# A change to a kernel

A Trainium2 kernel in Tile for eight cores. Each change is traced through the code before it is run; then its result is given, and at the end why.

## The inputs

From the reference program:

~~~python
kernel_name = 'mk_adj_ffn_d1_adj_r2_c822c0'
~~~

The reference program's inputs, by name, type and shape, before any split over the cores:

~~~text
x: bfloat16 [128, 128, 128]
adj: bfloat16 [128, 128, 128]
L0_gnn_W_rel: bfloat16 [128, 128]
L0_gnn_b_rel: bfloat16 [128]
L0_gnn_W_root: bfloat16 [128, 128]
L0_gnn_ln_gamma: bfloat16 [128]
L0_gnn_ln_beta: bfloat16 [128]
L0_ffn_Wg: bfloat16 [128, 8]
L0_ffn_bg: bfloat16 [8]
L0_ffn_W1: bfloat16 [8, 128, 256]
L0_ffn_b1: bfloat16 [8, 256]
L0_ffn_W2: bfloat16 [8, 256, 128]
L0_ffn_b2: bfloat16 [8, 128]
~~~

## The kernel

This version passes the check below. Lines that stand in the diff are not repeated here, as marked.

~~~python
from concourse import mybir
import concourse.bass as bass
from concourse.masks import make_identity
from concourse.libnrt import (
    PhysicalAddress,
    get_dma_mask_from_physical,
    logical_to_physical_core_id,
)
BF = mybir.dt.bfloat16
F32 = mybir.dt.float32
ALU = mybir.AluOpType
ACTF = mybir.ActivationFunctionType
ENG = mybir.EngineType
EPS = 1e-5
CADD = 0.25
BSC = 1.0 / (128 * CADD)
# ... lines 17 to 57 stand in the diff
class Plan:
    def __init__(self, slots):
        self.tasks, self.order, self.soft, self.slots = {}, [], [], slots
    def at(self, name, time):
        self.tasks[name] = dict(opts={}, fixed=time)
    def add(self, name, opts, fn, deps=(), alloc=None, free=None, lat=0, also=()):
        assert all(d in self.tasks for d in deps), (name, deps)
        self.tasks[name] = dict(opts=opts, fn=fn, deps=list(deps), alloc=alloc, free=free, lat=lat, also=dict(also))
        self.order.append(name)
    def link(self, a, b, w):
        self.soft.append((a, b, w))
    def run(self, filler):
        left = set(self.order)
        for item in ORDER.split():
            e, n = item.split(":")
            if n[0] == "~":
                filler(int(n[1:]))
                continue
            left.remove(n)
            t = self.tasks[n]
            if len(t["opts"]) > 1:
                t["fn"](e)
            else:
                t["fn"]()
        assert not left, left
def input_shard_spec():
    ax = ("core_a", "core_b", "hbm")
    return {"x": (ax, None, None), "adj": (ax, None, None)}
def kernel(tc, ins, outs):
    nc = tc.nc
    x, adj, out = ins["x"][:, :, :], ins["adj"][:, :, :], outs[0][:, :, :]
    from contextlib import ExitStack
    with ExitStack() as st:
        st.enter_context(tc.manual_schedule(engines={ENG.PE, ENG.Activation, ENG.DVE, ENG.Pool, ENG.SP}))
        const = st.enter_context(tc.sbuf_pool(name="const", bufs=1))
        work = st.enter_context(tc.sbuf_pool(name="work", bufs=5))
        xpool = st.enter_context(tc.sbuf_pool(name="xp", bufs=3))
        hpool = st.enter_context(tc.sbuf_pool(name="hp", bufs=4))
        pph = st.enter_context(tc.psum_pool(name="pph", bufs=2))
# ... lines 97 to 113 stand in the diff
        make_identity(nc, ident[:])
        warm = const.tile([128, 2], F32, name="warm")
        nc.vector.memset(warm[:], 0.0)
        nc.scalar.activation(warm[:, 0:1], warm[:, 1:2], ACTF.Gelu)
        mhalf = const.tile([128, 8], F32, name="mhalf")
# ... lines 119 to 125 stand in the diff
        cen = const.tile([128, 128], BF, name="cen")
        nc.vector.tensor_scalar(cen[:], ident[:], -1.0 / 128, None, op0=ALU.add)
        S = Plan({"pm": 3, "pph": 2, "ppo": 1, "hp": 4})
# ... lines 129 to 155 stand in the diff
        wc = const.tile([128, 256], BF, name="wc")
# ... lines 157 to 163 stand in the diff
        stage = {c: nc.dram_tensor(f"stage{c}", [SZ[c] * 128 * 128], BF, kind="Internal") for c in STAGED}
# ... lines 165 to 171 stand in the diff
            nc.tensor.matmul(p[:, 0:1], lhsT=rows[:, 0], rhs=one[:], start=True, stop=False)
            nc.tensor.matmul(p[:, 1:2], lhsT=rows[:, 1], rhs=one[:], start=False, stop=True)
        S.add("gbT", {PE: 120}, f, ["r0", "r1"], alloc="pm")
        S.add("gbf", {DVE: 67}, lambda: nc.vector.tensor_copy(gbf[:], P["gb"][:, 0:2]), ["gbT"], free="pm")
        S.add("wrg", {DVE: 196}, lambda: nc.vector.tensor_scalar(wrg[:], wr[:], gbf[:, 0:1], None, op0=ALU.mult), ["gbf", "wr0", "wr1"])
        S.add("bbc", {DVE: 163}, lambda: nc.vector.tensor_scalar(bbc[:], ones[:], gbf[:, 1:2], None, op0=ALU.mult), ["gbf"])
        def f():
# ... lines 179 to 185 stand in the diff
        def f():
            nc.gpsimd.memset(perm[:], 0.0)
            for b in range(2):
                for j in range(2):
                    nc.gpsimd.tensor_copy(perm[:, b, j, 64 * b:64 * b + 64], ident[:, j::2])
        S.add("perm", {POOL: 1400}, f, ["ident"])
# ... lines 192 to 212 stand in the diff
                nc.scalar.activation(dst[:, j], src[:, j], ACTF.Identity, scale=scale[:, j:j + 1], bias=bias[:, j:j + 1])
            else:
                engs[e].tensor_scalar(dst[:, j], src[:, j], scale[:, j:j + 1], bias[:, j:j + 1], op0=ALU.mult, op1=ALU.add)
        def front(c):
            n, X = SZ[c], f"{c}."
            xs, xc = xin[:, sl(c)], x1[:, sl(c)]
            W = lambda shape, dt, name: work.tile(shape, dt, name=name)
# ... lines 220 to 231 stand in the diff
                    nc.vector.bn_stats(t[a][:, q:q + 2].rearrange("p j s -> p (j s)"), src[:, q:q + 2].rearrange("p j d -> p d j"))
            S.add(X + "st1", {DVE: 170 * n}, lambda: stats(xs, "a"), [f"x{c}"])
            def f():
                t["vv"] = W([128, 2, n], F32, "vv")
                t["sc"] = W([128, 2, n], F32, "sc")
                nc.gpsimd.tensor_scalar(t["vv"][:, 0], t["a"][:, :, 2], (1.0 + EPS) / 128, EPS * EPS, op0=ALU.mult, op1=ALU.add)
                nc.gpsimd.tensor_tensor(t["sc"][:, 0], t["vv"][:, 0], mhalf[:, 0:n], op=ALU.pow)
            S.add(X + "pw2", {POOL: po2 + 230}, f, [X + "st1"])
            def f():
                nc.gpsimd.tensor_scalar(t["vv"][:, 1], t["a"][:, :, 2], 1.0 / 128, EPS, op0=ALU.mult, op1=ALU.add)
                nc.gpsimd.tensor_tensor(t["sc"][:, 1], t["vv"][:, 1], mhalf[:, 0:n], op=ALU.pow)
            S.add(X + "pw1", {POOL: po2 + 230}, f, [X + "pw2"])
            def f(e):
                t["sb"] = W([128, 2, n], F32, "sb")
                t["xh"] = W([128, n, 128], BF, "xh")
                engs[e].tensor_tensor(t["sb"][:, 0], t["a"][:, :, 1], t["sc"][:, 0], op=ALU.mult)
                engs[e].tensor_scalar(t["sb"][:, 0], t["sb"][:, 0], -1.0, CADD, op0=ALU.mult, op1=ALU.add)
            S.add(X + "sb0", {DVE: 250, POOL: 430}, f, [X + "pw2"])
            for j in range(n):
                S.add(X + f"xh{j}", {DVE: 223, POOL: 421, ACT: 400}, lambda e, j=j: lnrow(e, t["xh"], xs, j, t["sc"][:, 0], t["sb"][:, 0]), [X + "sb0"])
            def f(e):
                t["s1p"] = W([128, n], F32, "s1p")
                t["res"] = W([128, n, 128], F32, "res")
                engs[e].tensor_scalar(t["s1p"][:], t["sc"][:, 1], 1.0, None, op0=ALU.add)
                if e == DVE:
                    nc.vector.scalar_tensor_tensor(t["sb"][:, 1], t["a"][:, :, 1], -1.0, t["sc"][:, 1], op0=ALU.mult, op1=ALU.mult)
                else:
                    nc.gpsimd.tensor_tensor(t["sb"][:, 1], t["a"][:, :, 1], t["sc"][:, 1], op=ALU.mult)
                    nc.gpsimd.tensor_scalar(t["sb"][:, 1], t["sb"][:, 1], -1.0, None, op0=ALU.mult)
            S.add(X + "sb1", {DVE: 144, POOL: 560}, f, [X + "pw1", X + "sb0"])
            for j in range(n):
                S.add(X + f"res{j}", {POOL: 421, DVE: 256, ACT: 400}, lambda e, j=j: lnrow(e, t["res"], xs, j, t["s1p"], t["sb"][:, 1]), [X + "sb1"])
            for q in range((n + 1) // 2):
                w = min(2, n - 2 * q)
                def f(q=q, w=w):
                    if q == 0:
                        t["u"] = W([128, n, 2, 128], BF, "u")
                    p = t["pu", q] = pm.tile([128, 2, 2, 128], F32, name="pm")
# ... lines 270 to 276 stand in the diff
            def f():
                p = t["pb"] = pm.tile([128, n, 128], F32, name="pm")
                for j in range(n):
                    nc.tensor.matmul(p[:, j], lhsT=t["u"][:, j, 0], rhs=wc[:, 0:128], start=(j == 0), stop=False)
                    nc.tensor.matmul(p[:, j], lhsT=t["u"][:, j, 1], rhs=wc[:, 128:256], start=False, stop=(j == n - 1))
            S.add(X + "pb", {PE: 140 * n}, f, [X + f"u{q}" for q in range((n + 1) // 2)] + ["wc"], alloc="pm")
            S.add(X + "x1", {DVE: 66 + 134 * n}, lambda: nc.vector.scalar_tensor_tensor(xc, t["pb"][:], 0.0, t["res"][:], op0=ALU.max, op1=ALU.add),
                  [X + "pb"] + [X + f"res{j}" for j in range(n)], free="pm")
            S.add(X + "st2", {DVE: 170 * n + 60}, lambda: stats(xc, "b"), [X + "x1"])
            def f():
                t["ve"] = W([128, n], F32, "ve")
                t["rs"] = W([128, n], F32, "rs")
                nc.gpsimd.tensor_scalar(t["ve"][:], t["b"][:, :, 2], 1.0 / 128, EPS, op0=ALU.mult, op1=ALU.add)
                nc.gpsimd.tensor_tensor(t["rs"][:], t["ve"][:], mhalf[:, 0:n], op=ALU.pow)
            S.add(X + "pw3", {POOL: po2 + 230}, f, [X + "st2"])
            def f(e):
                t["rb"] = W([128, n], F32, "rb")
                t["xf"] = W([128, n, 128], BF, "xf")
                engs[e].tensor_tensor(t["rb"][:], t["b"][:, :, 1], t["rs"][:], op=ALU.mult)
                engs[e].tensor_scalar(t["rb"][:], t["rb"][:], -1.0, CADD, op0=ALU.mult, op1=ALU.add)
            S.add(X + "rb", {DVE: 250, POOL: 430}, f, [X + "pw3"])
            for j in range(n):
                S.add(X + f"xf{j}", {DVE: 256, POOL: 421, ACT: 400}, lambda e, j=j: lnrow(e, t["xf"], xc, j, t["rs"], t["rb"]), [X + "rb"])
            def f():
                p = t["pt"] = pm.tile([128, n, 128], BF, name="pm")
                for j in range(n):
                    nc.tensor.transpose(p[:, j], t["xf"][:, j], ident[:])
            S.add(X + "pt", {PE: 70 * n}, f, [X + f"xf{j}" for j in range(n)], alloc="pm")
            def f(e):
                t["xT"] = W([128, n, 128], BF, "xT")
                (nc.scalar.copy if e == ACT else nc.vector.tensor_copy)(t["xT"][:], t["pt"][:])
            S.add(X + "xT", {ACT: small, DVE: 66 * n + 66}, f, [X + "pt"], free="pm")
            def f():
                p = t["pg"] = pm.tile([128, n, 8], F32, name="pm")
                for j in range(n):
                    nc.tensor.matmul(p[:, j], lhsT=t["xT"][:, j], rhs=wgh[:], start=(j == 0), stop=False)
                    nc.tensor.matmul(p[:, j], lhsT=t["xT"][:, j], rhs=wgl[:], start=False, stop=(j == n - 1))
            S.add(X + "pg", {PE: 60 * n}, f, [X + "xT", "wgs"], alloc="pm")
            def f():
                t["sg"] = W([128, n, 8], F32, "sg")
                nc.vector.tensor_copy(t["sg"][:], t["pg"][:])
                t8 = W([128, n, 8], F32, "t8")
                for j in range(n):
                    nc.vector.max(t8[:, j], t["sg"][:, j])
                t["m"] = W([128, n, 8], BF, "m")
                nc.vector.tensor_tensor(t["m"][:], t["sg"][:], t8[:, :, 1:2].to_broadcast([128, n, 8]), op=ALU.is_ge)
            S.add(X + "m", {DVE: 77 * n + 400}, f, [X + "pg"], free="pm")
            def f():
                p = t["pmt"] = pm.tile([8, n, 128], BF, name="pm")
                for j in range(n):
                    nc.tensor.transpose(p[:, j], t["m"][:, j], ident[:])
            S.add(X + "pmt", {PE: 70 * n}, f, [X + "m"], alloc="pm")
            def f(e):
                t["mT"] = W([8, n, 128], BF, "mT")
                (nc.scalar.copy if e == ACT else nc.vector.tensor_copy)(t["mT"][:], t["pmt"][:])
            S.add(X + "mT", {DVE: 66 * n + 66, ACT: small}, f, [X + "pmt"], free="pm")
            if c in PE_MASK:
                for g in range(2):
                    def f(g=g):
                        if g == 0:
                            t["xe"] = xpool.tile([128, 8, n, 128], BF, name="xe")
                        p = t["pe", g] = pph.tile([128, 4, n, 128], F32, name="ph")
                        for e in range(4):
                            for j in range(n):
                                nc.tensor.matmul(
                                    p[:, e, j], lhsT=t["m"][:, j, 4 * g + e:4 * g + e + 1].to_broadcast([128, 128]), rhs=ident[:],
                                    start=(e % 2 == 0 and j == 0), stop=(e % 2 == 1 and j == n - 1),
                                )
                    S.add(X + f"pe{g}", {PE: 280 * n}, (lambda f: lambda: f())(f), [X + "m"] + ([X + f"pe{g - 1}"] if g else []), alloc="pph")
                    for e in range(0, 4, 2):
                        def f(e=e, g=g):
                            nc.vector.tensor_tensor(t["xe"][:, 4 * g + e:4 * g + e + 2], t["xT"][:].unsqueeze(1).to_broadcast([128, 2, n, 128]),
                                                    t["pe", g][:, e:e + 2], op=ALU.mult)
                        S.add(X + f"xe{(4 * g + e) // 2}", {DVE: 66 + 268 * n}, (lambda f: lambda: f())(f), [X + f"pe{g}"] + ([X + f"xe{2 * g}"] if e else []),
                              free="pph" if e == 2 else None)
            else:
                for e in range(8):
                    def f(e=e):
                        if "mbc" not in t:
                            t["mbc"] = xpool.tile([128, 8, n, 128], BF, name="mbc")
                            t["xe"] = xpool.tile([128, 8, n, 128], BF, name="xe")
                        nc.sync.dma_start(
                            out=t["mbc"][:, e].rearrange("p j t -> p (j t)"),
                            in_=t["mT"][e:e + 1].rearrange("p j t -> p (j t)").unsqueeze(1).to_broadcast([1, 128, n * 128]),
                        )
                    S.add(X + f"mb{e}", {SP: 555}, (lambda f: lambda: f())(f), [X + "mT"], lat=1600)
                for g in range(4):
                    def f(e, g=g):
                        engs[e].tensor_tensor(t["xe"][:, 2 * g:2 * g + 2], t["xT"][:].unsqueeze(1).to_broadcast([128, 2, n, 128]),
                                              t["mbc"][:, 2 * g:2 * g + 2], op=ALU.mult)
                    S.add(X + f"xe{g}", {DVE: 66 + 134 * n, POOL: 200 + 480 * n}, (lambda f: lambda e: f(e))(f), [X + f"mb{2 * g}", X + f"mb{2 * g + 1}"])
        def ffn(c):
            n, X = SZ[c], f"{c}."
            t = P[c]
# ... lines 371 to 391 stand in the diff
                S.add(X + f"G{e}", {ACT: 52 + 213 * n}, (lambda f: lambda: f())(f), [X + f"W1{e}"], alloc="hp", free="pph")
                def f(e=e):
# ... lines 394 to 405 stand in the diff
            S.add(X + "fin", {DVE: 66 + 134 * n},
                  lambda: nc.vector.tensor_tensor(outsb[:, sl(c)], t["po"][:], x1[:, sl(c)], op=ALU.add), [X + "W27"], free="ppo")
        orr = out.rearrange("(r b) n d -> n r b d", r=8)
        och = out.rearrange("(r b) n d -> r (b n d)", r=8)
        E = 128 * 128
        def store(c):
            nc.sync.dma_start(out=stage[c][:].rearrange("(b n d) -> n b d", n=128, d=128), in_=outsb[:, sl(c)])
        def send(cc, c):
            n = SZ[c]
            for arm in tc.SwitchCoreId([ENG.Pool, ENG.SP], n=256):
# ... lines 416 to 433 stand in the diff
                else:
                    to = PhysicalAddress.from_phys(pd)
                    if c in STAGED:
                        src = stage[c][:].rearrange("(p f) -> p f", p=128)
                    else:
                        src = outsb[:, sl(c)].rearrange("p j d -> p (j d)")
                    cc.remote_dma(
                        piece(r), src, remote_sem=cc.sems[c], pid=to.pnc, routing_id=to.rid,
                        dma_engine_mask=get_dma_mask_from_physical(arm.pa.phys, pd),
                    )
        for c in range(NCH):
            front(c)
        for c in range(NCH):
            ffn(c)
        seq = [(c, e) for c in range(NCH) for e in range(8)]
        for (c, e), (c2, e2) in zip(seq, seq[1:]):
            w = 1290 * SZ[c] // 4
# ... lines 451 to 466 stand in the diff
                wm["p"] = pph.tile([128, 2, 512], F32, name="ph")
            for _ in range(k):
                nc.tensor.matmul(wm["p"][:, 0, 0:128], lhsT=ones[:], rhs=ones[:], start=True, stop=True)
        S.run(filler)
        cm.__exit__(None, None, None)
~~~

## The check

Each version is built for the chip and then run in the instruction-level simulator with its race detector on. The run must end, and the outputs must be finite and agree with the reference within bounds. A version can fail by a data race, a semaphore race, a deadlock, NaN or inf, wrong values, a read of memory that it has not written, or a refusal by the build. The simulator fills memory that was never written with NaN and refuses most reads of bytes that still belong to an earlier tile. Tile gives a tile its slot at its first write; tiles of one tag take their slots in the order in which the code first writes them, while other ready work may be reordered; a deadlock over slots is found when the kernel is built. The race detector takes semaphore waits and drains, with what follows from them, as order. Queue order serves between TensorE's matmuls and transposes, except in the row-tile case below; on another engine it does not order a compute instruction's write after an earlier compute instruction's read, whatever the distance. It also counts as data races, when nothing orders them, two engines on one PSUM bank and 32-partition quadrant, reads included; two matmuls from different row tiles of one tiling mode into one bank and quadrant; and two Pool instructions in which different Q7 cores both read or both write the same 16 partitions, the cores being counted from each operand's start partition. A wait on an engine's compute instruction covers its earlier compute instructions. Most reads of SBUF or PSUM bytes last written under another tensor's name are refused, padding included.

## Change 1, to the kernel above

~~~diff
--- before.py
+++ after.py
@@ -17,41 +17,41 @@
 NB = 16
 SZ = [2, 4, 4, 4, 2]
 ORDER = """
-POOL:perm DVE:0.st1 POOL:0.pw2 PE:~22 PE:gbT POOL:0.pw1 DVE:0.sb0 PE:~2 PE:0.at DVE:0.xh0 DVE:gbf ACT:0.xh1
-DVE:wrg DVE:0.adjT DVE:1.st1 POOL:0.sb1 PE:~4 PE:0.pu0 ACT:0.res0 POOL:0.res1 DVE:bbc POOL:1.pw2 ACT:0.u0 PE:~5
-PE:wcm ACT:wc POOL:1.pw1 PE:~8 PE:0.pb DVE:1.sb0 PE:1.at DVE:1.xh0 DVE:0.x1 ACT:1.xh1 PE:w1m3 DVE:1.adjT
-ACT:1.xh3 DVE:1.sb1 POOL:1.xh2 PE:1.pu0 DVE:1.res3 ACT:w1c3 PE:wgm DVE:0.st2 POOL:1.res0 ACT:1.u0 PE:~3
-PE:1.pu1 DVE:1.res2 POOL:1.res1 DVE:2.st1 POOL:0.pw3 PE:~2 PE:w1m1 ACT:1.u1 DVE:wgs PE:1.pb POOL:2.pw2 ACT:w1c1
-DVE:0.rb DVE:0.xf1 PE:2.at DVE:1.x1 ACT:0.xf0 PE:w1m0 ACT:2.adjT POOL:2.pw1 DVE:1.st2 PE:0.pt PE:w1m2 ACT:w1c0
-DVE:2.sb0 ACT:0.xT PE:3.at DVE:2.xh1 ACT:w1c2 PE:0.pg POOL:1.pw3 DVE:2.xh0 DVE:2.xh3 DVE:2.xh2 ACT:3.adjT PE:~5
-PE:2.pu0 DVE:0.m PE:~2 PE:2.pu1 ACT:2.u0 POOL:open DVE:3.st1 PE:4.at ACT:2.u1 PE:0.pe0 DVE:1.rb ACT:4.adjT
-PE:0.pe1 DVE:1.xf1 ACT:1.xf2 DVE:0.xe0 PE:0.pmt ACT:1.xf0 PE:2.pb POOL:1.xf3 DVE:0.xe2 ACT:0.mT POOL:3.pw2
-PE:1.pt DVE:0.xe3 PE:0.b2 ACT:1.xT DVE:0.xe1 PE:0.W10 POOL:3.sb0 PE:1.pg ACT:0.G0 DVE:2.sb1 POOL:3.pw1 PE:0.W11
-DVE:3.xh1 DVE:1.m ACT:2.res1 PE:0.W12 PE:0.W20 ACT:2.res3 DVE:3.xh0 PE:1.pmt ACT:0.G1 DVE:3.xh2 POOL:2.res2
-PE:3.pu0 DVE:2.res0 ACT:0.G2 DVE:1.mT POOL:3.xh3 PE:0.W13 PE:0.W21 DVE:3.sb1 ACT:3.u0 SP:1.mb1 DVE:3.res3
-PE:3.pu1 DVE:2.x1 POOL:3.res2 PE:0.W22 ACT:0.G3 SP:1.mb0 POOL:3.res1 PE:0.W14 DVE:3.res0 ACT:3.u1 PE:0.W15
-SP:1.mb2 DVE:2.st2 PE:0.W23 ACT:0.G4 PE:3.pb SP:1.mb6 ACT:0.G5 DVE:4.st1 POOL:2.pw3 PE:0.W16 SP:1.mb3 DVE:3.x1
-PE:0.W24 ACT:0.G6 PE:0.W25 SP:1.mb4 PE:0.W17 DVE:1.xe0 PE:0.W26 POOL:2.rb SP:1.mb7 ACT:0.G7 DVE:3.st2
-POOL:2.xf3 PE:1.W10 ACT:2.xf2 SP:1.mb5 POOL:2.xf0 PE:1.W11 DVE:2.xf1 ACT:1.G0 POOL:4.pw2 DVE:1.xe1 PE:2.pt
-PE:0.W27 DVE:2.xT ACT:1.G1 POOL:4.pw1 PE:1.W12 DVE:4.sb0 DVE:4.xh1 PE:2.pg DVE:1.xe2 ACT:1.G2 POOL:4.xh0
-PE:1.W13 DVE:2.m POOL:4.sb1 PE:4.pu0 ACT:1.G3 PE:1.W14 POOL:3.pw3 DVE:4.res1 DVE:4.res0 PE:2.pmt DVE:0.fin
-ACT:4.u0 PE:1.W15 DVE:2.mT SP:store0 DVE:3.rb PE:1.b2 SP:2.mb1 DVE:3.xf2 PE:4.pb ACT:3.xf1 DVE:1.xe3 POOL:3.xf3
-PE:1.W20 SP:2.mb0 ACT:3.xf0 DVE:4.x1 PE:1.W21 ACT:1.G5 SP:2.mb4 DVE:4.st2 PE:3.pt SP:2.mb3 DVE:4.x1b POOL:4.pw3
-PE:1.W22 ACT:1.G4 DVE:3.xT SP:2.mb5 PE:1.W16 DVE:2.xe0 POOL:4.rb SP:2.mb6 PE:3.pg ACT:1.G6 PE:1.W17 POOL:4.xf1
-SP:2.mb7 DVE:3.m POOL:4.xf0 PE:1.W23 SP:2.mb2 PE:4.pt ACT:1.G7 PE:1.W24 DVE:2.xe2 POOL:send0 PE:3.pmt DVE:4.xT
-PE:2.W10 DVE:3.mT PE:2.W11 DVE:2.xe3 ACT:2.G0 PE:1.W25 DVE:2.xe1 PE:1.W26 ACT:2.G1 PE:1.W27 PE:2.W12 DVE:1.fin
-SP:3.mb3 PE:2.W13 ACT:2.G2 SP:3.mb2 PE:2.b2 SP:3.mb1 PE:4.pg PE:2.W20 ACT:2.G3 DVE:4.m SP:3.mb0 PE:2.W14
-SP:3.mb7 PE:2.W21 ACT:2.G4 DVE:3.xe1 SP:3.mb6 PE:2.W15 SP:3.mb5 PE:2.W22 ACT:2.G5 DVE:3.xe0 PE:2.W16 SP:store1
-SP:3.mb4 PE:4.pmt PE:2.W23 ACT:2.G6 DVE:4.mT DVE:3.xe3 SP:4.mb6 PE:2.W24 PE:2.W17 SP:4.mb3 PE:3.W10 SP:4.mb5
-ACT:2.G7 DVE:3.xe2 PE:2.W25 SP:4.mb7 PE:2.W26 ACT:3.G0 POOL:send1 PE:2.W27 PE:3.W11 DVE:2.fin PE:3.W12 ACT:3.G1
-DVE:4.xe3 PE:3.b2 PE:3.W20 ACT:3.G2 PE:3.W13 PE:3.W21 SP:store2 ACT:3.G3 PE:3.W14 SP:4.mb0 PE:3.W22 SP:4.mb2
-ACT:3.G4 PE:3.W15 SP:4.mb1 PE:3.W23 SP:4.mb4 ACT:3.G5 PE:3.W16 POOL:send2 PE:3.W24 DVE:4.xe1 ACT:3.G6 PE:3.W17
-DVE:4.xe0 PE:3.W25 DVE:4.xe2 ACT:3.G7 PE:4.W10 PE:3.W26 ACT:4.G0 PE:3.W27 PE:4.W11 DVE:3.fin PE:4.W12 ACT:4.G1
-PE:4.b2 POOL:send3 ACT:4.G2 PE:4.W13 PE:4.W14 ACT:4.G3 PE:4.W20 PE:4.W21 ACT:4.G4 PE:4.W15 PE:4.W22 ACT:4.G5
-PE:4.W16 PE:4.W23 ACT:4.G6 PE:4.W17 PE:4.W24 ACT:4.G7 PE:4.W25 PE:4.W26 PE:4.W27 ACT:4.fin POOL:send4
+POOL:perm DVE:0.st1 POOL:0.pw2 PE:~25 PE:gbT POOL:0.pw1 DVE:0.sb0 DVE:0.xh0 DVE:gbf ACT:0.xh1 DVE:wrg DVE:bbc
+PE:~10 PE:0.pu0 DVE:0.sb1 DVE:1.st1 ACT:0.res0 POOL:0.res1 PE:wcm ACT:0.u0 POOL:1.pw2 ACT:wc PE:~9 PE:0.pb
+PE:~3 PE:w1b DVE:0.x1 POOL:1.sb0 PE:wgm DVE:0.st2 PE:w1m1 POOL:1.pw1 DVE:1.xh3 ACT:1.xh0 PE:w1m0 DVE:wgs
+ACT:w1c1 DVE:1.xh1 DVE:1.xh2 PE:1.pu0 DVE:2.st1 POOL:0.pw3 PE:1.pu1 ACT:1.u0 DVE:1.sb1 DVE:1.res1 ACT:1.u1
+POOL:2.pw2 DVE:1.res3 DVE:0.rb ACT:1.res2 PE:~17 PE:1.pb DVE:0.xf0 ACT:w1c0 DVE:1.res0 DVE:0.xf1 POOL:2.pw1
+DVE:2.sb0 PE:~6 PE:0.pt DVE:2.xh2 DVE:2.xh0 ACT:2.xh3 DVE:1.x1 ACT:2.xh1 ACT:0.xT PE:~16 PE:2.pu0 DVE:1.st2
+POOL:2.sb1 PE:0.pg PE:2.pu1 ACT:2.res2 POOL:2.res3 DVE:0.m POOL:1.pw3 ACT:2.u0 DVE:4.st1 ACT:2.res1 PE:~11
+PE:0.pmt PE:0.pe0 DVE:3.st1 ACT:2.u1 POOL:1.rb PE:0.pe1 ACT:0.mT DVE:0.xe0 ACT:2.res0 POOL:1.xf1 PE:0.b2
+PE:2.pb DVE:0.xe1 ACT:1.xf2 POOL:open ACT:1.xf0 DVE:0.xe2 PE:0.W10 ACT:1.xf3 ACT:0.G0 DVE:0.xe3 PE:1.pt
+POOL:3.pw2 PE:0.W11 DVE:2.x1 ACT:1.xT PE:0.W20 ACT:0.G1 PE:1.pg DVE:2.st2 PE:0.W12 POOL:3.sb0 PE:0.W13 ACT:0.G2
+DVE:1.m PE:0.W21 POOL:3.xh3 ACT:0.G3 POOL:2.pw3 PE:0.W14 DVE:3.xh0 PE:1.pmt DVE:3.xh1 ACT:3.xh2 PE:0.W15
+DVE:1.mT ACT:0.G4 PE:3.pu0 PE:3.pu1 POOL:4.pw2 SP:1.mb1 DVE:2.rb ACT:3.u0 PE:0.W16 DVE:2.xf0 PE:0.W22 SP:1.mb0
+ACT:0.G5 DVE:2.xf1 PE:0.W23 DVE:2.xf3 POOL:4.sb0 PE:0.W24 ACT:3.u1 DVE:2.xf2 SP:1.mb7 PE:0.W25 POOL:4.pw1
+DVE:4.xh1 PE:2.pt ACT:0.G6 DVE:4.xh0 SP:1.mb2 PE:3.pb DVE:2.xT POOL:3.pw1 SP:1.mb4 DVE:4.sb1 PE:0.W26
+DVE:4.res1 ACT:4.res0 PE:0.W17 DVE:1.xe0 SP:1.mb3 PE:2.pg ACT:0.G7 PE:4.pu0 SP:1.mb5 DVE:2.m POOL:3.sb1
+PE:1.W10 ACT:4.u0 SP:1.mb6 PE:0.W27 DVE:3.res2 POOL:3.res0 ACT:1.G0 PE:4.pb DVE:3.res3 POOL:3.res1 PE:2.pmt
+DVE:0.fin PE:1.W11 DVE:4.x1 SP:store0 DVE:4.x1b ACT:2.mT PE:1.b2 DVE:1.xe1 ACT:1.G1 PE:1.W20 SP:2.mb1 DVE:3.x1
+PE:1.W12 SP:2.mb7 DVE:3.x1b POOL:1.xe2 PE:1.W13 SP:2.mb6 ACT:1.G2 DVE:3.st2 PE:1.W21 SP:2.mb4 DVE:4.st2
+ACT:1.G3 POOL:3.pw3 SP:2.mb3 PE:1.W14 DVE:1.xe3 SP:2.mb2 PE:1.W22 ACT:1.G4 DVE:2.xe3 SP:2.mb0 PE:1.W23
+POOL:3.rb PE:1.W15 POOL:send0 DVE:3.xf1 ACT:3.xf3 POOL:4.pw3 DVE:3.xf2 PE:1.W24 DVE:3.xf0 ACT:1.G5 PE:3.pt
+DVE:2.xe1 POOL:4.rb PE:1.W16 DVE:4.xf0 POOL:4.xf1 ACT:3.xT PE:1.W17 DVE:2.xe0 ACT:1.G6 PE:3.pg PE:1.W25 DVE:3.m
+ACT:1.G7 PE:2.W10 SP:2.mb5 PE:3.pmt ACT:2.G0 PE:2.W11 DVE:3.mT PE:1.W26 SP:3.mb6 ACT:2.G1 PE:2.W12 SP:3.mb4
+PE:1.W27 DVE:2.xe2 SP:3.mb7 ACT:2.G2 PE:2.W13 SP:3.mb2 DVE:1.fin PE:4.pt PE:2.W14 SP:3.mb3 ACT:2.G3 DVE:4.xT
+PE:2.b2 SP:store1 PE:2.W20 SP:3.mb5 DVE:3.xe3 PE:2.W21 ACT:2.G4 SP:3.mb1 PE:2.W22 SP:3.mb0 DVE:3.xe1 PE:4.pg
+PE:2.W15 DVE:4.m PE:2.W16 ACT:2.G5 DVE:3.xe2 POOL:send1 PE:4.pmt PE:2.W23 DVE:4.mT ACT:2.G6 DVE:3.xe0 PE:2.W17
+PE:2.W24 ACT:2.G7 PE:2.W25 PE:3.W10 PE:2.W26 ACT:3.G0 SP:4.mb6 PE:2.W27 SP:4.mb1 PE:3.W11 DVE:2.fin SP:4.mb5
+PE:3.W12 ACT:3.G1 SP:4.mb3 PE:3.b2 SP:4.mb4 ACT:3.G2 PE:3.W13 SP:4.mb0 PE:3.W20 ACT:3.G3 SP:store2 PE:3.W14
+SP:4.mb2 PE:3.W21 SP:4.mb7 ACT:3.G4 DVE:4.xe2 PE:3.W15 DVE:4.xe0 PE:3.W22 ACT:3.G5 PE:3.W16 DVE:4.xe1
+POOL:send2 PE:3.W23 DVE:4.xe3 ACT:3.G6 PE:3.W17 PE:3.W24 ACT:3.G7 PE:3.W25 PE:4.W10 PE:4.W11 ACT:4.G0 PE:3.W26
+ACT:4.G1 PE:4.W12 PE:3.W27 ACT:4.G2 PE:4.W13 ACT:3.fin PE:4.W14 ACT:4.G4 PE:4.b2 POOL:send3 PE:4.W20 PE:4.W21
+ACT:4.G3 PE:4.W15 PE:4.W22 ACT:4.G5 PE:4.W16 PE:4.W23 ACT:4.G6 PE:4.W17 PE:4.W24 ACT:4.G7 PE:4.W25 PE:4.W26
+PE:4.W27 ACT:4.fin POOL:send4
 """
 STAGED = tuple(range(len(SZ) - 2))
-PERM = (len(SZ) - 1,)
+PERM = (len(SZ) - 2, len(SZ) - 1)
 PE_MASK = (0,)
 OFF = [sum(SZ[:i]) for i in range(len(SZ))]
 NCH = len(SZ)
@@ -97,17 +97,15 @@
         ppo = st.enter_context(tc.psum_pool(name="ppo", bufs=1))
         pm = st.enter_context(tc.psum_pool(name="pm", bufs=3))
         xin = const.tile([128, NB, 128], BF, name="xin")
-        adjn = const.tile([128, NB, 128], BF, name="adjn")
         wr = const.tile([128, 256], BF, name="wr")
         rows = const.tile([1, 3, 128], BF, name="rows")
         w1raw = const.tile([128, 8, 256], BF, name="w1raw")
-        b1row = const.tile([1, 2048], BF, name="b1row")
+        b1row = const.tile([97, 512], BF, name="b1row")
         w2 = const.tile([128, 8, 256], BF, name="w2")
         wg = const.tile([128, 8], BF, name="wg")
         bgrow = const.tile([1, 8], BF, name="bgrow")
         b2 = const.tile([8, 128], BF, name="b2")
         xr = x.rearrange("b n d -> n b d")
-        ar = adj.rearrange("b n d -> n b d")
         def sl(c):
             return slice(OFF[c], OFF[c] + SZ[c])
         ident = const.tile([128, 128], BF, name="ident")
@@ -119,7 +117,7 @@
         nc.vector.memset(mhalf[:], -0.5)
         one = const.tile([1, 1], BF, name="one")
         nc.vector.memset(one[:], 1.0)
-        bsc = const.tile([1, 128], BF, name="bsc")
+        bsc = const.tile([97, 128], BF, name="bsc")
         nc.vector.memset(bsc[:], BSC)
         ones = const.tile([128, 128], BF, name="ones")
         nc.vector.memset(ones[:], BSC)
@@ -129,27 +127,28 @@
         def load(name, dst, src, time, eng=nc.sync):
             eng.dma_start(out=dst, in_=src)
             S.at(name, time)
+        adjT = const.tile([128, NB, 128], BF, name="adjT")
+        def load_adj(name, lo, hi, time):
+            nc.sync.dma_start_transpose(out=adjT[:, lo:hi].rearrange("p b n -> p (b n)"), in_=adj[lo:hi].rearrange("b n d -> (b n) d"))
+            S.at(name, time)
         load("x0", xin[:, sl(0)], xr[:, sl(0)], 2300)
-        load("wr0", wr[:, 0:128], ins["L0_gnn_W_rel"][:, :], 2700)
-        load("r0", rows[:, 0], ins["L0_gnn_ln_gamma"][:].unsqueeze(0), 2800)
-        load("wr1", wr[:, 128:256], ins["L0_gnn_W_root"][:, :], 3300)
+        load("r0", rows[:, 0], ins["L0_gnn_ln_gamma"][:].unsqueeze(0), 2700, nc.scalar)
+        load("wr0", wr[:, 0:128], ins["L0_gnn_W_rel"][:, :], 3300, nc.scalar)
+        load("wr1", wr[:, 128:256], ins["L0_gnn_W_root"][:, :], 3800, nc.scalar)
         load("r1", rows[:, 1], ins["L0_gnn_ln_beta"][:].unsqueeze(0), 3400, nc.gpsimd)
         load("r2", rows[:, 2], ins["L0_gnn_b_rel"][:].unsqueeze(0), 3400, nc.gpsimd)
-        load("a0", adjn[:, sl(0)], ar[:, sl(0)], 4000)
-        load("x1", xin[:, sl(1)], xr[:, sl(1)], 4700)
-        load("w1", w1raw[:], ins["L0_ffn_W1"][:, :, :].rearrange("e d h -> d e h"), 6300)
-        load("a1", adjn[:, sl(1)], ar[:, sl(1)], 7000)
-        load("b1", b1row[:], ins["L0_ffn_b1"][:, :].rearrange("e h -> (e h)").unsqueeze(0), 7000)
+        load_adj("aA", 0, OFF[2], 4300)
+        load("x1", xin[:, sl(1)], xr[:, sl(1)], 4800)
+        load("w1", w1raw[:], ins["L0_ffn_W1"][:, :, :].rearrange("e d h -> d e h"), 6600)
+        load("b1", b1row[0:97:32], ins["L0_ffn_b1"][:, :].rearrange("(q e) h -> q (e h)", q=4), 6700)
         load("wg", wg[:], ins["L0_ffn_Wg"][:, :], 7000)
         load("bg", bgrow[:], ins["L0_ffn_bg"][:].unsqueeze(0), 7000)
         load("x2", xin[:, sl(2)], xr[:, sl(2)], 7800)
-        load("w2", w2[:], ins["L0_ffn_W2"][:, :, :].rearrange("e (p two) d -> p e (two d)", two=2), 9400)
-        load("b2", b2[:], ins["L0_ffn_b2"][:, :], 9400)
-        load("a2", adjn[:, sl(2)], ar[:, sl(2)], 10200)
-        load("x3", xin[:, sl(3)], xr[:, sl(3)], 11000)
-        load("a3", adjn[:, sl(3)], ar[:, sl(3)], 11800)
-        load("x4", xin[:, sl(4)], xr[:, sl(4)], 12200)
-        load("a4", adjn[:, sl(4)], ar[:, sl(4)], 12600)
+        load_adj("aB", OFF[2], NB, 9600)
+        load("w2", w2[:], ins["L0_ffn_W2"][:, :, :].rearrange("e (p two) d -> p e (two d)", two=2), 11300)
+        load("b2", b2[:], ins["L0_ffn_b2"][:, :], 11300)
+        for c in range(3, NCH):
+            load(f"x{c}", xin[:, sl(c)], xr[:, sl(c)], 11500 + 400 * c)
         gbf = const.tile([128, 2], F32, name="gbf")
         wrg = const.tile([128, 256], BF, name="wrg")
         bbc = const.tile([128, 128], BF, name="bbc")
@@ -157,7 +156,6 @@
         wgh = const.tile([128, 8], BF, name="wgh")
         wgl = const.tile([128, 8], BF, name="wgl")
         w1c = const.tile([128, 8, 256], BF, name="w1c")
-        adjT = const.tile([128, NB, 128], BF, name="adjT")
         x1 = const.tile([128, NB, 128], F32, name="x1")
         outsb = const.tile([128, NB, 128], BF, name="outsb")
         big = const.tile([128, 8, NB * 128], BF, name="big")
@@ -165,7 +163,7 @@
         S.at("ident", 550)
         S.at("cen", 800)
         PE, ACT, DVE, POOL, SP = "PE", "ACT", "DVE", "POOL", "SP"
-        copy = {ACT: nc.scalar.copy, DVE: nc.vector.tensor_copy}
+        copy = {ACT: nc.scalar.copy, DVE: nc.vector.tensor_copy, POOL: nc.gpsimd.tensor_copy}
         P = {}
         def f():
             P["gb"] = p = pm.tile([128, 512], F32, name="pm")
@@ -179,7 +177,7 @@
             P["wc"] = p = pm.tile([128, 512], F32, name="pm")
             nc.tensor.matmul(p[:, 0:256], lhsT=cen[:], rhs=wrg[:], start=True, stop=False)
             nc.tensor.matmul(p[:, 0:256], lhsT=bbc[:], rhs=wr[:], start=False, stop=False)
-            nc.tensor.matmul(p[:, 128:256], lhsT=bsc[:], rhs=rows[:, 2], start=False, stop=True)
+            nc.tensor.matmul(p[:, 128:256], lhsT=bsc[0:1], rhs=rows[:, 2], start=False, stop=True)
         S.add("wcm", {PE: 540}, f, ["wrg", "bbc", "cen", "r2"], alloc="pm")
         S.add("wc", {ACT: 264, DVE: 330}, lambda e: copy[e](wc[:], P["wc"][:, 0:256]), ["wcm"], free="pm")
         perm = const.tile([128, 2, 2, 128], BF, name="perm")
@@ -192,21 +190,26 @@
         def f():
             P["wg"] = p = pm.tile([128, 512], F32, name="pm")
             nc.tensor.matmul(p[:, 0:8], lhsT=cen[:], rhs=wg[:], start=True, stop=False)
-            nc.tensor.matmul(p[:, 0:8], lhsT=bsc[:], rhs=bgrow[:], start=False, stop=True)
+            nc.tensor.matmul(p[:, 0:8], lhsT=bsc[0:1], rhs=bgrow[:], start=False, stop=True)
         S.add("wgm", {PE: 120}, f, ["wg", "bg", "cen"], alloc="pm")
         def f():
             nc.vector.tensor_copy(wgh[:], P["wg"][:, 0:8])
             nc.vector.tensor_tensor(wgl[:], P["wg"][:, 0:8], wgh[:], op=ALU.subtract)
         S.add("wgs", {DVE: 200}, f, ["wgm"], free="pm")
-        def w1prep(q):
-            def f():
-                P["w1", q] = p = pm.tile([128, 512], F32, name="pm")
-                nc.tensor.matmul(p[:], lhsT=cen[:], rhs=w1raw[:, 2 * q:2 * q + 2, :], start=True, stop=False)
-                nc.tensor.matmul(p[:], lhsT=bsc[:], rhs=b1row[:, q * 512:(q + 1) * 512], start=False, stop=True)
-            S.add(f"w1m{q}", {PE: 640}, f, ["w1", "b1", "cen"], alloc="pm")
-            S.add(f"w1c{q}", {ACT: 478, DVE: 602}, lambda e: copy[e](w1c[:, 2 * q:2 * q + 2, :], P["w1", q][:]), [f"w1m{q}"], free="pm")
-        for q in range(4):
-            w1prep(q)
+        def f():
+            for g in range(2):
+                P["w1", g] = pph.tile([128, 2, 512], F32, name="ph")
+            for q in range(4):
+                nc.tensor.matmul(P["w1", q // 2][:, q % 2], lhsT=bsc[32 * q:32 * q + 1], rhs=b1row[32 * q:32 * q + 1], start=True, stop=False)
+        S.add("w1b", {PE: 300}, f, ["b1"], alloc="pph")
+        def w1prep(g):
+            def f():
+                for q in range(2 * g, 2 * g + 2):
+                    nc.tensor.matmul(P["w1", g][:, q % 2], lhsT=cen[:], rhs=w1raw[:, 2 * q:2 * q + 2, :], start=False, stop=True)
+            S.add(f"w1m{g}", {PE: 540}, f, ["w1", "cen", "w1b"], alloc="pph" if g else None)
+            S.add(f"w1c{g}", {ACT: 910, DVE: 1135}, lambda e: copy[e](w1c[:, 4 * g:4 * g + 4, :], P["w1", g][:].rearrange("p q (e h) -> p (q e) h", e=2)), [f"w1m{g}"], free="pph")
+        for g in range(2):
+            w1prep(g)
         engs = {DVE: nc.vector, POOL: nc.gpsimd}
         def lnrow(e, dst, src, j, scale, bias):
             if e == ACT:
@@ -220,12 +223,6 @@
             small = 50 + 107 * n
             po2 = 345 + 160 * n
             t = P[c] = {}
-            def f():
-                p = P[X + "at"] = pm.tile([128, n, 128], BF, name="pm")
-                for j in range(n):
-                    nc.tensor.transpose(p[:, j], adjn[:, OFF[c] + j], ident[:])
-            S.add(X + "at", {PE: 70 * n}, f, [f"a{c}", "ident"], alloc="pm")
-            S.add(X + "adjT", {ACT: small, DVE: 66 * n + 66}, lambda e: copy[e](adjT[:, sl(c)], P[X + "at"][:]), [X + "at"], free="pm")
             def stats(src, a):
                 t[a] = W([128, n, 3], F32, a + "s6")
                 for q in range(0, n, 2):
@@ -270,7 +267,7 @@
                     for j in range(w):
                         nc.tensor.matmul(p[:, j, 0], lhsT=t["xh"][:, 2 * q + j], rhs=adjT[:, OFF[c] + 2 * q + j], start=(j == 0), stop=False)
                         nc.tensor.matmul(p[:, j, 1], lhsT=t["xh"][:, 2 * q + j], rhs=ident[:], start=False, stop=(j == w - 1))
-                S.add(X + f"pu{q}", {PE: 140 * w}, (lambda f: lambda: f())(f), [X + f"xh{2 * q + j}" for j in range(w)] + [X + "adjT"] + ([X + f"pu{q - 1}"] if q else []), alloc="pm")
+                S.add(X + f"pu{q}", {PE: 140 * w}, (lambda f: lambda: f())(f), [X + f"xh{2 * q + j}" for j in range(w)] + ["aA" if c < 2 else "aB"] + ([X + f"pu{q - 1}"] if q else []), alloc="pm")
                 def g(e, q=q, w=w):
                     (nc.scalar.copy if e == ACT else nc.vector.tensor_copy)(t["u"][:, 2 * q:2 * q + w], t["pu", q][:, 0:w])
                 S.add(X + f"u{q}", {ACT: 50 + 214 * w, DVE: 66 + 268 * w}, (lambda g: lambda e: g(e))(g), [X + f"pu{q}"], free="pm")
@@ -371,21 +368,21 @@
             def f():
                 t["po"] = ppo.tile([128, n, 128], F32, name="po")
                 for j in range(n):
-                    lhsT = t["mT"][:].rearrange("p b (m two) -> p b m two", two=2)[:, :, :, j] if c in PERM else t["mT"][:, j]
+                    lhsT = t["mT"][:].rearrange("p b (m two) -> p b m two", two=2)[:, j // 2 * 2:j // 2 * 2 + 2, :, j % 2] if c in PERM else t["mT"][:, j]
                     nc.tensor.matmul(t["po"][:, j], lhsT=lhsT, rhs=b2[:], start=(j == 0), stop=False)
                     if c in PERM:
                         for b in range(2):
-                            nc.tensor.matmul(t["po"][:, j], lhsT=perm[:, b, j], rhs=t["x1b"][:, b], start=False, stop=False)
+                            nc.tensor.matmul(t["po"][:, j], lhsT=perm[:, b, j % 2], rhs=t["x1b"][:, j // 2 * 2 + b], start=False, stop=False)
             if c in PERM:
-                t["x1b"] = const.tile([128, 2, 128], BF, name="x1b")
-                S.add(X + "x1b", {ACT: 270, DVE: 200}, lambda e: copy[e](t["x1b"][:], x1[:, sl(c)]), [X + "x1"])
+                t["x1b"] = const.tile([128, n, 128], BF, name=f"x1b{c}")
+                S.add(X + "x1b", {ACT: 50 + 107 * n, DVE: 100 + 67 * n, POOL: 140 + 240 * n}, lambda e: copy[e](t["x1b"][:], x1[:, sl(c)]), [X + "x1"])
             S.add(X + "b2", {PE: (210 if c in PERM else 70) * n}, f, [X + "mT", "b2"] + ([X + "x1b", "perm"] if c in PERM else []) + ([f"{c - 1}.fin"] if c else []), alloc="ppo")
             for e in range(8):
                 def f(e=e):
                     ph = t["ph", e] = pph.tile([128, 2, 512], F32, name="ph")
                     for k in range(2):
                         nc.tensor.matmul(ph[:, k, 0:n * 128], lhsT=w1c[:, e, k::2], rhs=t["xe"][:, e], start=True, stop=True)
-                S.add(X + f"W1{e}", {PE: 132 * n}, (lambda f: lambda: f())(f), [X + f"xe{e // 2}", f"w1c{e // 2}"] + ([X + f"W1{e - 1}"] if e else [f"{c - 1}.W17"] if c else []), alloc="pph")
+                S.add(X + f"W1{e}", {PE: 136 * n}, (lambda f: lambda: f())(f), [X + f"xe{e // 2}", f"w1c{e // 4}"] + ([X + f"W1{e - 1}"] if e else [f"{c - 1}.W17"] if c else []), alloc="pph")
                 def f(e=e):
                     t["h", e] = hpool.tile([128, 2, n * 128], BF, name="h")
                     nc.scalar.activation(t["h", e][:], t["ph", e][:, :, 0:n * 128], ACTF.Gelu)
@@ -394,12 +391,12 @@
                     for k in range(2):
                         hk = t["h", e][:, k]
                         for j in range(n):
-                            lhsT = hk.rearrange("p (b m two) -> p b m two", b=2, two=2)[:, :, :, j] if c in PERM else hk[:, j * 128:(j + 1) * 128]
+                            lhsT = hk.rearrange("p (b m two) -> p b m two", b=n, two=2)[:, j // 2 * 2:j // 2 * 2 + 2, :, j % 2] if c in PERM else hk[:, j * 128:(j + 1) * 128]
                             nc.tensor.matmul(
                                 t["po"][:, j], lhsT=lhsT, rhs=w2[:, e, k * 128:(k + 1) * 128],
                                 start=False, stop=(e == 7 and k == 1 and j == n - 1),
                             )
-                S.add(X + f"W2{e}", {PE: 132 * n}, (lambda f: lambda: f())(f), [X + f"G{e}", X + (f"W2{e - 1}" if e else "b2"), "w2"], free="hp")
+                S.add(X + f"W2{e}", {PE: 136 * n}, (lambda f: lambda: f())(f), [X + f"G{e}", X + (f"W2{e - 1}" if e else "b2"), "w2"], free="hp")
             if c in PERM:
                 S.add(X + "fin", {ACT: 50 + 107 * n, DVE: 66 + 134 * n}, lambda e: copy[e](outsb[:, sl(c)], t["po"][:]), [X + "W27"], free="ppo")
                 return
@@ -416,18 +413,25 @@
                 r = arm.logical % 8
                 pd = logical_to_physical_core_id(arm.logical - r, arm.node_id_4 & 1, trn_type="TRN2")
                 piece = lambda q: big[:, q, OFF[c] * 128:(OFF[c] + n) * 128]
+                def pairs(rs, q):
+                    o = och[rs, (OFF[c] + q) * E:(OFF[c] + q + 2) * E]
+                    return o.rearrange("(p f) -> p f", p=128) if rs == 0 else o.rearrange("r (p f) -> p r f", p=128)
                 if r == 0:
                     if c == 0:
                         cc.wait_entry_barrier(synchronizes=[big[:]])
                     if c in PERM:
-                        nc.sync.dma_start(out=och[0, OFF[c] * E:(OFF[c] + n) * E].rearrange("(p f) -> p f", p=128), in_=outsb[:, sl(c)].rearrange("p j d -> p (j d)"))
+                        for q in range(0, n, 2):
+                            nc.sync.dma_start(out=pairs(0, q), in_=outsb[:, OFF[c] + q:OFF[c] + q + 2].rearrange("p j d -> p (j d)"))
                     else:
                         nc.sync.dma_start(out=orr[:, 0, sl(c)], in_=outsb[:, sl(c)])
                     cc.wait_inc(cc.sems[c], 3 * 16 + 4 * 8, acquire=[piece(slice(1, 8))])
-                    if c in STAGED + PERM:
+                    if c in STAGED:
                         nc.sync.dma_start(
                             out=och[1:8, OFF[c] * E:(OFF[c] + n) * E].rearrange("r (p f) -> p r f", p=128), in_=piece(slice(1, 8)),
                         )
+                    elif c in PERM:
+                        for q in range(0, n, 2):
+                            nc.sync.dma_start(out=pairs(slice(1, 8), q), in_=big[:, 1:8, (OFF[c] + q) * 128:(OFF[c] + q + 2) * 128])
                     else:
                         for j in range(n):
                             nc.sync.dma_start(out=orr[:, 1:8, OFF[c] + j], in_=big[:, 1:8, (OFF[c] + j) * 128:(OFF[c] + j + 1) * 128])
@@ -451,16 +455,18 @@
             S.link(f"{c}.W1{e}", f"{c2}.W1{e2}", w)
             S.link(f"{c}.W2{e}", f"{c2}.W2{e2}", w)
         box = {}
+        probe = const.tile([1, 1], BF, name="probe")
         cm = tc.collective(replica_groups=[list(range(8))], shared_outs=[big[:]], sems=NCH)
         def enter():
+            nc.gpsimd.tensor_copy(probe[:], adjT[0:1, NB - 1, 0:1])
             box["cc"] = cm.__enter__()
-        S.add("open", {POOL: 1600}, enter, ["0.pw3"])
+        S.add("open", {POOL: 1600}, enter, ["0.pw3", "aA", "aB", "1.pw3"])
         for c in range(NCH):
             if c in STAGED:
                 S.add(f"store{c}", {SP: 400}, (lambda c: lambda: store(c))(c), [f"{c}.fin"], lat=2500)
             S.add(f"send{c}", {POOL: 300}, (lambda c: lambda: send(box["cc"], c))(c),
                   [f"{c}.fin", "open"] + ([f"send{c - 1}"] if c else []) + ([f"store{c}"] if c in STAGED else []),
-                  also={SP: 3500 if c in STAGED else 2500 + 400 * SZ[c]}, lat=6000 if c == NCH - 1 else 0)
+                  also={SP: 3500 if c in STAGED else 2800 + 200 * SZ[c]}, lat=6000 if c == NCH - 1 else 0)
         wm = {}
         def filler(k):
             if "p" not in wm:
~~~

### Trace

1. Hunks in order.
- `ORDER`: a new issue order. The `at`/`adjT` tasks go, `w1b` is added, `w1m0..3` become `w1m0..1`, and fillers `PE:~k` move.
- `PERM` becomes chunks 3 and 4.
- `adjn` is removed. `b1row` becomes [97, 512], `bsc` [97, 128].
- Loads: `adjT` is filled by two `dma_start_transpose` calls. Three loads move to `nc.scalar`, and `b1row[0:97:32]` is strided.
- `copy` gains POOL. `wcm` and `wgm` use `bsc[0:1]`.
- W1 preparation moves from `pm` tiles to two `pph` tiles, tag `ph`.
- `pu` depends on `aA`/`aB`.
- FFN: `b2`, `x1b` and `W2` index with `j // 2`, `j % 2`.
- `send`: `pairs`, two stages per PERM chunk of four.
- `enter`: a Pool `probe` copy reads `adjT`; `open` gets more dependencies.

2. Transposed load. Does `adjT` get the layout `pu` reads? The source `adj[lo:hi]` as `(b n) d` has 6·128 rows by 128 columns for `aA` and 10·128 for `aB`. The output is [128, rows], so partition d, column b·128+n holds adj[b, n, d], the same as the removed TensorE transpose. The type is bf16, the destination is SBUF, the dims are multiples of 16, and the issuer is SP. Both calls are on one stream, so the two-stream corruption that the Trainium skill's "DMA: Bandwidth & Descriptors" page describes does not apply between them. Closed.

3. Transpose against the collective. Could a remote write overlap `aB`? `nc.gpsimd.tensor_copy(probe[:], adjT[0:1, NB - 1, 0:1])` reads the last column block, which `aB` writes, so Pool waits for that DMA before `cm.__enter__()`. `aA` is earlier on the same stream, and its data feeds `0.pu0`, then `0.x1`, `0.st2` and `0.pw3`, all ahead of `open`. Closed on those lines.

4. Bias rows. `rearrange("(q e) h -> q (e h)", q=4)` gives 4 rows of 512, landing at partitions 0, 32, 64, 96. In `w1b`, `lhsT=bsc[32 * q:32 * q + 1]` is [1, 128] and the rhs is [1, 512]; both start at the same legal row position, and `bsc` is memset over all 97 partitions. The four outputs are 2 KiB each, so q = 0..3 take four separate banks: no two row tiles share a bank. `start=True` clears each bank, and `w1m` adds with `start=False`. Sound arithmetic and no bank conflict, once the tiles have slots.

5. `w1c`: PSUM [128, 2, 512] is viewed as [128, 4, 256], with strides 512 and 256 merging into one. The destination `w1c[:, 4g:4g+4]` has that shape. `f"w1c{e // 4}"` names the right half. Fine.

6. PSUM slots of tag `ph`. How many tiles live at once? `pph` has `bufs=2`, each tile [128, 2, 512] fp32 = 4 KiB, two banks. The filler reads `if "p" not in wm: wm["p"] = pph.tile([128, 2, 512], F32, name="ph")`, so its tile is made once and every later `PE:~k` writes that same tile. The name is `ph`, shared with `pe`, `W1` and now `w1`.
First trip: `PE:~25` writes `wm["p"]`, which takes slot 0.
`PE:~10`, `PE:~9` and `PE:~3` write it again.
Then `PE:w1b`: q = 0 writes `P["w1", 0]` first, taking slot 1. q = 1 uses its other bank. q = 2 writes `P["w1", 1]` first and needs a third slot.

7. What frees slot 0 or slot 1? In the new order, after `w1b` PE still issues `w1m1`, `w1m0`, `1.pu0`, `1.pu1`, then `PE:~17`, `PE:~6`, `PE:~16` and `PE:~11`. All four fillers write `wm["p"]`, so the last access of that tile is on PE, after `w1b`. A tile's release depends on all its accessors, so slot 0 stays held until `~11` has run. Slot 1 belongs to `P["w1", 0]`, whose remaining accessors are `PE:w1m0` and `ACT:w1c0`; `w1m0` also comes after `w1b` on PE.

8. Could order be relaxed so that the fillers or `w1m0` go ahead? `tc.manual_schedule(engines={ENG.PE, ...})` names PE, and `S.run` emits in `ORDER`. The Trainium skill's "TensorE: Matmul & The Clock Gate" page has matmuls start and complete in program order, with only weight loads pulled ahead. So q = 2 waits for a release that needs matmuls queued behind it. Running all fillers first would need `~17` past `w1b`, against the listed order. The cycle is PE on PE: `w1b` third matmul → release of `wm["p"]` → `~11` → `w1b`; the other exit is `w1b` → release of `w1 0` → `w1m0` → `w1b`.

9. Did the earlier version have this? There the last filler is the `PE:~2` between `2.pu0` and `2.pu1`, and the first other `ph` tile is `0.pe0`, later on PE; `w1m` used `pm`. So `wm["p"]` could be released before it mattered. The change moves `ph` use ahead of four fillers. `Plan` does not guard it: `run` ignores `alloc`, `free` and `deps`.

10. Remaining places. `perm[:, b, j % 2]` with `x1b[:, j // 2 * 2 + b]` takes pairs 0–1 and 2–3, matching the lhsT slices of `mT` and `hk`, each [K, 2, 64, one parity]. `x1b` is written by DVE before `b2` for chunks 3 and 4. `pairs` splits a chunk of 4 into q = 0, 2 of 2·E elements, and output row order (b', m) with pair j agrees with a contiguous (p f) split. The wait count `3 * 16 + 4 * 8` is untouched, as the remote sends still go once per core. `3.x1b` and `4.x1b` both appear in `ORDER`. No fault here.

11. Weighing. The new arithmetic, transposes and output addressing hold up. The one finding is certain on every schedule: three `ph` tiles are live at once in a two-slot tag, with both releases behind the waiting matmul on its own engine. It would be met when the kernel is built, where a deadlock over slots is found. The forecast is a deadlock.

Verdict before the run: it deadlocks (chance of passing: 8 in 100).

### Result

The version deadlocked.

~~~text
concourse.bass_interp.DeadlockException: Deadlock detected!
Tile ph_281 (needed by I-284, InstMatmult from kernel.py::203) is waiting for a slot of tag 'ph' (without tag= or offset=, a tile's tag is its name) of pool 'pph' (bufs=2); all of that tag's slots are held by ph_188, ph_280.
If the tiles on a line above must be live at the same time, raise bufs= for their tag or give some of them another tag.
Core 0, ins I-285, InstMatmult from kernel.py::203 deadlocked waiting for instruction I-284, InstMatmult from kernel.py::203 to start in instruction I-285
Core 0, ins I-292, InstMatmult from kernel.py::192 deadlocked waiting for instruction I-285, InstMatmult from kernel.py::203 to start in instruction I-292
Core 0, ins I-293, InstMatmult from kernel.py::193 deadlocked waiting for instruction I-292, InstMatmult from kernel.py::192 to start in instruction I-293
Core 0, ins I-296, InstMatmult from kernel.py::208 deadlocked waiting for instruction I-285, InstMatmult from kernel.py::203 to start in instruction I-296
Core 0, ins I-296, InstMatmult from kernel.py::208 deadlocked waiting for instruction I-293, InstMatmult from kernel.py::193 to start in instruction I-296
Core 0, ins I-296, InstMatmult from kernel.py::208 deadlocked waiting for instruction I-284, InstMatmult from kernel.py::203 to start in instruction I-296
Core 0, ins I-297, InstMatmult from kernel.py::208 deadlocked waiting for instruction I-296, InstMatmult from kernel.py::208 to start in instruction I-297
Core 0, ins I-302, InstMatmult from kernel.py::208 deadlocked waiting for instruction I-297, InstMatmult from kernel.py::208 to start in instruction I-302
Core 0, ins I-303, InstMatmult from kernel.py::208 deadlocked waiting for instruction I-302, InstMatmult from kernels/tile_own_c
~~~

## Trying a fix

Steps 6 and 7 found it. ph_188 is the fillers' single tile and ph_280 is P["w1", 0], so ph_281, P["w1", 1], finds no slot of bufs=2 at I-284 in w1b. The fillers need a tile per call, so that its slot is released before w1b.

~~~diff
--- before.py
+++ after.py
@@ -470,6 +470,5 @@
         wm = {}
         def filler(k):
-            if "p" not in wm:
-                wm["p"] = pph.tile([128, 2, 512], F32, name="ph")
+            wm["p"] = pph.tile([128, 2, 512], F32, name="ph")
             for _ in range(k):
                 nc.tensor.matmul(wm["p"][:, 0, 0:128], lhsT=ones[:], rhs=ones[:], start=True, stop=True)
~~~

Fillers 25, 10, 9 and 3 end before w1b, leaving it both slots. Filler 17 takes a slot after w1c1, which stands earlier in ORDER; the later fillers reuse a slot that filler 17 or w1c0 gives back, and pe0 and pe1 follow. PSUM stays at eight banks. The main risk is a fault that the deadlock hid, in the transposed loads, the bias row tiles or the sends. Chance of passing: 82 in 100.

The patched version passed the check.

The pass confirms that renewing the filler tile on each call breaks the slot cycle, and shows no second fault in the check; the patched version was not run on a chip. The patch cures the fault and keeps all of the change. `~17`, and PE's work behind it, now waits for `w1c1` to release a slot. "The fillers need a tile per call" is too strong: a single filler tile of one bank in `ppo` under tag `po`, first needed otherwise at `0.b2`, after the last filler, would also break the cycle. It would have to be of one bank, since the pools already take all eight and the slots of a tag are sized to its largest tile.

## Why change 1 failed

The rule, borne out by the message and the pass, is that tiles of one tag which must be live together need that many `bufs`, or another tag. A tile created once and written by every filler stays live up to the last filler.

Before the change that was harmless: `w1m` used `pm`, and the first other `ph` tile, that of `0.pe0`, came after the last filler, so one slot sufficed for the warm-up.

On a chip. The build stops while the instructions are being ordered, so no program exists and nothing reaches a chip.

The trace in hindsight. Steps 6 and 7 decided it, and they hold.

Step 7 leaves `wgm`, and between the fillers `1.pb`, `0.pt`, `2.pu0`, `0.pg` and `2.pu1`, out of its PE list, which changes nothing.

Step 9 holds on recount. In the earlier `ORDER` the last filler is the `PE:~2` before `2.pu1`, and `0.pe0` comes after it.

The pass of the patched version agrees, for the simulator, with what steps 2 to 5 and 10 found, since the patch touches only the filler. Step 10's "once per core" is borne out by the one `cc.remote_dma` in the `else` arm of `send`, which each core other than r = 0 runs.

To carry over. When a change allocates new tiles under an existing pool tag, list every tile of that tag by first write and last access in the issue order, including a long-lived warm-up tile created once. Compare the number live at once with `bufs`, above all where the releasing instructions follow on the same in-order engine.
